# A change to a kernel

A Trainium2 kernel in raw Bass for eight cores. Each change is traced through the code before it is run; then its result is given, and at the end why.

## The inputs

The reference program's inputs, by name, type and shape, before any split over the cores:

~~~text
x: float32 [16, 128, 256]
ctx_2048: float32 [16, 128, 256]
mask_BxS2_bk0: bool [16, 128]
L0_attn_ln_g: float32 [256]
L0_attn_ln_b: float32 [256]
L0_attn_Wq: float32 [256, 256]
L0_attn_bq: float32 [256]
L0_attn_Wk: float32 [256, 256]
L0_attn_bk: float32 [256]
L0_attn_Wv: float32 [256, 256]
L0_attn_bv: float32 [256]
L0_attn_Wo: float32 [256, 256]
L0_attn_bo: float32 [256]
L0_xattn_norm_w: float32 [256]
L0_xattn_wq: float32 [256, 256]
L0_xattn_wk: float32 [256, 256]
L0_xattn_wv: float32 [256, 256]
L0_xattn_wo: float32 [256, 256]
L0_xattn_wg: float32 [256, 256]
L0_ffn_gate_w: float32 [8, 256]
L0_ffn_wd: float32 [8, 64, 256]
L0_ffn_bd: float32 [8, 64]
L0_ffn_wu: float32 [8, 256, 64]
L0_ffn_bu: float32 [8, 256]
L0_ffn_ws_d: float32 [64, 256]
L0_ffn_bs_d: float32 [64]
L0_ffn_ws_u: float32 [256, 64]
L0_ffn_bs_u: float32 [256]
~~~

## The kernel

This version passes the check below. Parts that the changes do not touch are left out, as marked.

~~~python
import concourse.bass as bass
from concourse import mybir
from contextlib import ExitStack
F32 = mybir.dt.float32
BF16 = mybir.dt.bfloat16
U8 = mybir.dt.uint8
ALU = mybir.AluOpType
ACT = mybir.ActivationFunctionType
AX = mybir.AxisListType
CORES = 8
BATCH = 16
NB = BATCH // CORES
P = 128
D = 256
KC = D // P
NH = 16
DH = D // NH
NR = 4
NJ = 2
HJ = NH // NJ
HP = HJ // 2
NE = 8
BD = 64
EC = NE * BD // P
HALF = KC * P
SCALE = DH ** -0.5
BIG = -1.0e30
EPS_LN = 1e-5
EPS_RMS = 1e-6
EPS_R = EPS_LN * EPS_RMS / (1.0 + EPS_RMS)
def decoder_layer(nc, x, ctx_in, mask_rows_in, mask_cols_in, cols_in, rows_in, wa_in, wo_a_in, wb_in, wdn_in,
                  wup_in, wsu_in, bsd_in, out):
    es = ExitStack()
    with es:
        def sb(name, shape, dt=F32):
            return es.enter_context(nc.sbuf_tensor(name, shape, dt))
        def sem(name):
            return es.enter_context(nc.semaphore(name))
        def each(name, shape, dt=F32):
            return [sb(f"{name}{b}", shape, dt) for b in range(NB)]
        def sems(names):
            return [[sem(f"{n}{b}") for b in range(NB)] for n in names.split()]
        identf = sb("identf", [P, P])
        identb = sb("identb", [P, P], BF16)
        ones = sb("ones", [P, P])
        warm_bf = sb("warm_bf", [P, P], BF16)
        neg_half = sb("neg_half", [P, 2])
        causal = sb("causal", [P, P], BF16)
        later = sb("later", [P, P], BF16)
        drop = sb("drop", [P, P], BF16)
        head_of = sb("head_of", [P, HP])
        head_row = sb("head_row", [P, HP, P], BF16)
        parity = sb("parity", [P, 2])
        wa = sb("wa", [P, 3, KC, D])
        wo_a = sb("wo_a", [P, KC, D])
        wb = sb("wb", [P, 5, KC, D])
        wdn = sb("wdn", [P, KC, NE * BD + BD + NE])
        wup = sb("wup", [P, EC, D])
        wsu = sb("wsu", [P, D])
        vecs = sb("vecs", [P, 5 * KC + EC])
        g_col, b_col, nw_col = (vecs[:, i * KC:(i + 1) * KC] for i in range(3))
        bq_col, bk_col = (vecs[:, i * KC:(i + 1) * KC] for i in range(3, 5))
        bd_col = vecs[:, 5 * KC:]
        nw_rms = sb("nw_rms", [P, KC])
        bsd_col = sb("bsd_col", [BD, 1])
        row_bc = sb("row_bc", [P, 3, D])
        mask_u8 = sb("mask_u8", [P, NB, P], U8)
        maskc_u8 = sb("maskc_u8", [P, NB], U8)
        mask_f = sb("mask_f", [P, NB, P])
        mask_any = sb("mask_any", [P, NB])
        none_valid = sb("none_valid", [P, NB])
        valid = sb("valid", [P, NB])
        counted = sb("counted", [P, NB])
        key_bias = sb("key_bias", [P, NB])
        mask_bf = sb("mask_bf", [P, NB, P], BF16)
        x_in, xn, x_bo = (each(n, [P, D]) for n in ("x_in", "xn", "x_bo"))
        c_t = sb("c_t", [P, NB, KC, P])
        t1, t2, t3 = (each(n, [P, KC, P]) for n in ("t1_", "t2_", "t3_"))
        q_a, q_b = (each(n, [P, KC, 2, P]) for n in ("q_a", "q_b"))
        k_a, k_b = (each(n, [P, KC, P]) for n in ("k_a", "k_b"))
        v_a, v_b = (each(n, [P, NH // 2, 3, DH]) for n in ("v_a", "v_b"))
        den_a = sb("den_a", [P, 3, DH])
        den_b = each("den_b", [P, 3, DH])
        nm = each("nm", [P, NR, 32], BF16)
        nmt = each("nmt", [P, P], BF16)
        e = each("e", [P, NR, KC, 2, P])
        rec = each("rec", [P, HALF])
        o_t = each("o_t", [P, KC, P])
        y_b, z_b, gate, x1, xr, x2, x2_b, o_out = (each(n, [P, D]) for n in (
            "y_b", "z_b", "gate", "x1_", "xr", "x2_", "x2_b", "o_out"))
        parts = sb("parts", [P, 4, NB, 12])
        mv_x, mv_a, mv_r, mv_b, mv_c = (each(n, [P, 2]) for n in ("mv_x", "mv_a", "mv_r", "mv_b", "mv_c"))
        rs_x, rs_a, rs_r, rs_b, rs_c = (each(n, [P, 1]) for n in ("rs_x", "rs_a", "rs_r", "rs_b", "rs_c"))
        warm = sb("warm", [P, 1])
        lg, top8, is_above, is_second, count, taken, chosen, share, comb = (
            each(n, [P, NE]) for n in "lg top8 is_above is_second count taken chosen share comb".split())
        middle, above = (each(n, [P, 1]) for n in ("middle", "above"))
        h, hc = (each(n, [P, EC, P]) for n in ("h", "hc"))
        hs = each("hs", [P, P])
        S = es.enter_context(nc.psum_tensor("S", [P, NR, KC, 2, P], F32))
        GA, GB = ([es.enter_context(nc.psum_tensor(f"{n}{b}", [P, 512], F32)) for b in range(NB)] for n in ("GA", "GB"))
        (vec_ld, mask_ld, c_ld, wq_ld, wk_ld, wv_ld, woa_ld, rows_ld, wkv_ld, wqg_ld, wob_ld, wdn_ld, wup_ld,
         wsu_ld, bsd_ld) = (sem(n) for n in "vec_ld mask_ld c_ld wq_ld wk_ld wv_ld woa_ld rows_ld wkv_ld wqg_ld "
                            "wob_ld wdn_ld wup_ld wsu_ld bsd_ld".split())
        x_ld, = sems("x_ld")
        out_st = sem("out_st")
        (warm_ok, fill_ok, ident_ok, pattern_ok, head_ok, rows_ok, keys_ok) = (
            sem(n) for n in "warm_ok fill_ok ident_ok pattern_ok head_ok rows_ok keys_ok".split())
        (max_mm, nm_ok, mt_mm, mt_sb, s_mm, e_ok, sum_mm, att_mm, o_ok, wo_mm) = sems(
            "max_mm nm_ok mt_mm mt_sb s_mm e_ok sum_mm att_mm o_ok wo_mm")
        (vex_ok, rsx_ok, xn_ok, xbo_ok, t1_mm, t1_sb, qa_mm, qa_sb, ka_mm, ka_sb, va_mm, vr_sb, va_sb, em_ok, ver_ok,
         rsr_ok, vea_ok, rsa_ok, rec_ok, xr_ok, x1_ok) = sems(
             "vex_ok rsx_ok xn_ok xbo_ok t1_mm t1_sb qa_mm qa_sb ka_mm ka_sb va_mm vr_sb va_sb em_ok ver_ok "
             "rsr_ok vea_ok rsa_ok rec_ok xr_ok x1_ok")
        (kb_mm, kb_sb, vb_mm, vb_sb, den_ok, t2_mm, t2_sb, qb_mm, qb_sb, gate_mm, gate_ok, veb_ok, rsb_ok, x2_ok,
         x2b_ok) = sems("kb_mm kb_sb vb_mm vb_sb den_ok t2_mm t2_sb qb_mm qb_sb gate_mm gate_ok veb_ok rsb_ok x2_ok x2b_ok")
        (t3_mm, t3_sb, lg_mm, lg_sb, mid_ok, share_ok, h_mm, h_ok, hs_mm, hs_ok, comb_ok, ct_mm, ct_sb, ce_mm, hc_ok,
         up_mm, vec_ok, rsc_ok, out_ok) = sems(
             "t3_mm t3_sb lg_mm lg_sb mid_ok share_ok h_mm h_ok hs_mm hs_ok comb_ok ct_mm ct_sb ce_mm hc_ok "
             "up_mm vec_ok rsc_ok out_ok")
        def job(n, j):
            return n * NJ + j + 1
        def chunks(t):
            return t.rearrange("p (c t) -> p c t", c=KC)
        def bank(r):
            return S[:, r, :, :, :].rearrange("p c a k -> p (c a k)")
        def up_bank(b):
            return (GA[0], bank(3))[b][:, 0:D]
        def spread_bank(b):
            return (GB[0], bank(1))[b]
        def turned(b):
            return GB[b][:, 0:P // 2].bitcast(BF16)
        def flat(t):
            return t.rearrange("p c t -> p (c t)")
        def pairs(t):
            return t.rearrange("p (h a d) -> p h a d", a=2, d=DH)
        block = es.enter_context(nc.Block())
        @block.sync
        def _(sp):
            def load(dst, src, loaded):
                sp.dma_start(dst, src).then_inc(loaded, 16)
            load(x_in[0][:, :], x[0], x_ld[0])
            load(wa[:, 0], wa_in[:, 0], wq_ld)
            load(x_in[1][:, :], x[1], x_ld[1])
            load(wa[:, 1], wa_in[:, 1], wk_ld)
            load(wa[:, 2], wa_in[:, 2], wv_ld)
            load(c_t[:, :, :, :], ctx_in, c_ld)
            load(wb[:, 2:4], wb_in[:, 2:4], wkv_ld)
            load(mask_u8[:, :, :].rearrange("p b k -> p (b k)"), mask_rows_in.to_broadcast([P, NB * P]), mask_ld)
            load(maskc_u8[:, :], mask_cols_in, mask_ld)
            load(wo_a[:, :, :], wo_a_in, woa_ld)
            load(row_bc[:, :, :].rearrange("p a n -> p (a n)"), rows_in.to_broadcast([P, 3 * D]), rows_ld)
            load(wb[:, 0:2], wb_in[:, 0:2], wqg_ld)
            load(wb[:, 4], wb_in[:, 4], wob_ld)
            load(wdn[:, :, :], wdn_in, wdn_ld)
            load(bsd_col[:, :], bsd_in, bsd_ld)
            load(wup[:, :, :], wup_in, wup_ld)
            load(wsu[:, :], wsu_in, wsu_ld)
            for b in range(NB):
                sp.wait_ge(out_ok[b], 1)
                sp.dma_start(out[b], o_out[b][:, :]).then_inc(out_st, 16)
            sp.wait_ge(out_st, 16 * NB)
        @block.gpsimd
        def _(pool):
            gp = nc.gpsimd
            def rstd(b, mv, rs, ve_ok, rs_ok):
                pool.wait_ge(ve_ok[b], 1)
                gp.tensor_tensor(rs[b][:, :], mv[b][:, 1:2], neg_half[:, 0:1], ALU.pow).then_inc(rs_ok[b], 1)
            def residual_a(b):
                if b == 0:
                    pool.wait_ge(rows_ld, 16)
                pool.wait_ge(xn_ok[b], 1)
                gp.tensor_tensor(x_bo[b][:, :], x_in[b][:, :], row_bc[:, 0, :], ALU.add).then_inc(xbo_ok[b], 1)
            def residual_c(b):
                pool.wait_ge(x2_ok[b], 1)
                gp.tensor_tensor(x2_b[b][:, :], x2[b][:, :], row_bc[:, 1, :], ALU.add).then_inc(x2b_ok[b], 1)
            def counted_keys(b):
                if b == 0:
                    pool.wait_ge(keys_ok, 1)
                gp.tensor_tensor(den_b[b][:, 0::2, :], den_a[:, 0::2, :],
                                 counted[:, b:b + 1].unsqueeze(1).to_broadcast([P, 2, DH]), ALU.mult).then_inc(den_ok[b], 1)
            def value_bias(b):
                if b == 0:
                    pool.wait_ge(rows_ld, 16)
                pool.wait_ge(vr_sb[b], 1)
                gp.tensor_tensor(v_a[b][:, :, 0::2, :], v_a[b][:, :, 0::2, :], pairs(row_bc[:, 2, :]), ALU.add).then_inc(va_sb[b], 1)
            def drop_later_keys(b):
                pool.wait_ge(e_ok[b], job(0, 0))
                weights = e[b][:, 0:2, :, :, :].rearrange("p r c a q -> p (r c a) q")
                gp.affine_select(out=weights, in_=weights, compare_op=ALU.is_ge, fill=0.0, base=0, pattern=[[0, HJ], [1, P]],
                                 channel_multiplier=-1).then_inc(em_ok[b], 1)
            gp.memset(identf[:, :], 0.0)
            gp.memset(identb[:, :], 0.0).then_inc(ident_ok, 1)
            pool.wait_ge(ident_ok, 1)
            for ident in (identf, identb):
                last = gp.affine_select(out=ident[:, :], in_=ident[:, :], compare_op=ALU.not_equal, fill=1.0,
                                        base=0, pattern=[[-1, P]], channel_multiplier=1)
            last.then_inc(ident_ok, 1)
            gp.memset(causal[:, :], 0.0)
            gp.memset(later[:, :], 0.0).then_inc(pattern_ok, 1)
            for b in range(NB):
                gp.memset(v_a[b][:, :, 1, :], 0.0)
                gp.memset(v_b[b][:, :, 1, :], 0.0)
                gp.memset(den_b[b][:, 1, :], 0.0).then_inc(den_ok[b], 1)
            pool.wait_ge(pattern_ok, 1)
            gp.affine_select(out=causal[:, :], in_=causal[:, :], compare_op=ALU.is_ge, fill=BIG,
                             base=0, pattern=[[-1, P]], channel_multiplier=1)
            gp.affine_select(out=later[:, :], in_=later[:, :], compare_op=ALU.is_ge, fill=BIG,
                             base=0, pattern=[[1, P]], channel_multiplier=-1).then_inc(pattern_ok, 1)
            pool.wait_ge(fill_ok, 1)
            rstd(0, mv_x, rs_x, vex_ok, rsx_ok)
            rstd(1, mv_x, rs_x, vex_ok, rsx_ok)
# ... lines 213 to 219 left out
            rstd(0, mv_a, rs_a, vea_ok, rsa_ok)
            drop_later_keys(1)
            rstd(1, mv_r, rs_r, ver_ok, rsr_ok)
            rstd(1, mv_a, rs_a, vea_ok, rsa_ok)
            counted_keys(1)
            rstd(0, mv_b, rs_b, veb_ok, rsb_ok)
            residual_c(0)
            rstd(1, mv_b, rs_b, veb_ok, rsb_ok)
            residual_c(1)
            rstd(0, mv_c, rs_c, vec_ok, rsc_ok)
            rstd(1, mv_c, rs_c, vec_ok, rsc_ok)
        @block.scalar
        def _(act):
            ac = nc.scalar
            act.dma_start(vecs[:, :], cols_in).then_inc(vec_ld, 16)
            act.wait_ge(fill_ok, 1)
            ac.activation(warm[:, :], neg_half[:, 0:1], ACT.Exp)
            act.wait_ge(head_ok, 1)
            ac.activation(head_row[:, :, :], head_of[:, :].unsqueeze(2).to_broadcast([P, HP, P]), ACT.Copy).then_inc(rows_ok, 1)
            act.wait_ge(vec_ld, 16)
            def normed_a(b):
                act.wait_ge(t1_mm[b], 1)
                ac.activation(t1[b][:, 0, :], GA[b][:, 0:P], ACT.Identity, scale=g_col[:, 0:1],
                              bias=b_col[:, 0:1]).then_inc(t1_sb[b], 1)
            def keys_a(b):
                act.wait_ge(ka_mm[b], 1)
                for c in range(KC):
                    last = ac.activation(k_a[b][:, c, :], GA[b][:, c * P:(c + 1) * P], ACT.Identity, bias=bk_col[:, c:c + 1])
                last.then_inc(ka_sb[b], 1)
            def values_a(b):
                act.wait_ge(va_mm[b], 1)
                ac.activation(v_a[b][:, :, 0::2, :], pairs(GA[b][:, 0:D]), ACT.Copy).then_inc(vr_sb[b], 1)
            def values_b(b):
                if b == 0:
                    act.wait_ge(keys_ok, 1)
                act.wait_ge(vb_mm[b], 1)
                ac.activation(v_b[b][:, :, 0::2, :], pairs(GA[b][:, 0:D]), ACT.Copy,
                              scale=valid[:, b:b + 1]).then_inc(vb_sb[b], 1)
            def keys_b(b):
                act.wait_ge(kb_mm[b], 1)
                ac.activation(flat(k_b[b][:, :, :]), GA[b][:, 0:HALF], ACT.Copy).then_inc(kb_sb[b], 1)
            def turned_maxima(n, b):
                act.wait_ge(mt_mm[b], n + 1)
                ac.activation(nmt[b][:, :], turned(b), ACT.Copy).then_inc(mt_sb[b], 1)
            def weights(n, b, j):
                act.wait_ge(s_mm[b], n + 1)
                ac.activation(e[b][:, 2 * j:2 * j + 2, :, :, :].rearrange("p r c a q -> p (r c a q)"),
                              S[:, 2 * j:2 * j + 2, :, :, :].rearrange("p r c a q -> p (r c a q)"), ACT.Exp,
                              scale=SCALE, bias=(0.0, key_bias[:, b:b + 1])[n]).then_inc(e_ok[b], 1)
            def gate_b(b):
                act.wait_ge(gate_mm[b], 1)
                ac.activation(gate[b][:, :], GA[b][:, 0:D], ACT.Tanh, scale=0.5).then_inc(gate_ok[b], 1)
            def share_of_two(b):
                act.wait_ge(mid_ok[b], 1)
                ac.activation(share[b][:, :], lg[b][:, :], ACT.Tanh, bias=middle[b][:, :]).then_inc(share_ok[b], 1)
            def turned_weights(b):
                act.wait_ge(ct_mm[b], 1)
                ac.activation(hs[b][BD:BD + NE, :], bank(2)[0:NE, 0:P], ACT.Copy).then_inc(ct_sb[b], 1)
            def turned_x2():
                act.wait_ge(t3_mm[1], 1)
                ac.activation(t3[1][:, 0, :], GA[1][:, 0:P], ACT.Copy).then_inc(t3_sb[1], 1)
            def shared_inner(b):
                if b == 0:
                    act.wait_ge(bsd_ld, 16)
                act.wait_ge(hs_mm[b], 1)
                ac.activation(hs[b][0:BD, :], GB[b][0:BD, 0:P], ACT.Gelu, bias=bsd_col[:, :]).then_inc(hs_ok[b], 1)
            def inner(b):
                act.wait_ge(h_mm[b], 1)
                for j in range(EC):
                    last = ac.activation(h[b][:, j, :], GA[b][:, j * P:(j + 1) * P], ACT.Gelu, bias=bd_col[:, j:j + 1])
                last.then_inc(h_ok[b], 1)
            def last_weights():
                weights(1, 1, 1)
                ac.activation(warm[:, :], neg_half[:, 0:1], ACT.Gelu)
# ... lines 294 to 327 left out
        def _(dve):
            v = nc.vector
            def statistics(b, i, y):
                v.bn_stats(parts[:, i, b, 0:6], y)
                dve.drain()
            def gathered(b, i, mv, ve_ok):
                v.bn_aggr(mv[b][:, :], parts[:, i, b, 0:9 + 3 * (i == 1)]).then_inc(ve_ok[b], 1)
            def normed(dst, y, mv, rs):
                return v.tensor_scalar(dst, y, mv[:, 0:1], rs[:, 0:1], ALU.subtract, ALU.mult)
            def statistics_x(b):
                dve.wait_ge(x_ld[b], 16)
                statistics(b, 0, x_in[b][:, :])
                gathered(b, 0, mv_x, vex_ok)
            def norm_x(b):
                dve.wait_ge(rsx_ok[b], 1)
                normed(xn[b][:, :], x_in[b][:, :], mv_x[b], rs_x[b]).then_inc(xn_ok[b], 1)
            def normed_a(b):
                dve.wait_ge(t1_mm[b], 1)
                v.tensor_scalar(t1[b][:, 1, :], GB[b][:, 0:P], g_col[:, 1:2], b_col[:, 1:2], ALU.mult,
                                ALU.add).then_inc(t1_sb[b], 1)
            def queries_a(b):
                dve.wait_ge(qa_mm[b], 1)
                for c in range(KC):
                    last = v.scalar_tensor_tensor(out=q_a[b][:, c, :, :],
                                                  in0=GB[b][:, c * P:(c + 1) * P].unsqueeze(1).to_broadcast([P, 2, P]),
                                                  scalar=bq_col[:, c:c + 1], in1=parity[:, :].unsqueeze(2).to_broadcast([P, 2, P]),
                                                  op0=ALU.add, op1=ALU.mult)
                last.then_inc(qa_sb[b], 1)
            def normed_b(b):
                dve.wait_ge(t2_mm[b], 1)
                v.tensor_tensor(t2[b][:, :, :], chunks(GB[b][:, 0:HALF]), nw_rms[:, :].unsqueeze(2).to_broadcast([P, KC, P]),
                                ALU.mult).then_inc(t2_sb[b], 1)
            def queries_b(b):
                dve.wait_ge(qb_mm[b], 1)
                for a in range(2):
                    last = v.tensor_scalar(q_b[b][:, :, a, :], chunks(GB[b][:, 0:HALF]), parity[:, a:a + 1], None, ALU.mult)
                last.then_inc(qb_sb[b], 1)
            def maxima(n, b):
                dve.wait_ge(max_mm[b], n + 1)
                v.tensor_reduce(nm[b][:, :, 0:HP], S[:, :, :, :, :].rearrange("p r c a k -> p r (c a) k"),
                                op=ALU.max, axis=AX.X, negate=True).then_inc(nm_ok[b], 1)
            def attended(n, b):
                dve.wait_ge(sum_mm[b], n + 1)
                v.reciprocal(rec[b][:, :], GA[b][:, 0:HALF]).then_inc(rec_ok[b], 1)
                dve.drain()
                dve.wait_ge(att_mm[b], n + 1)
                v.tensor_tensor(flat(o_t[b][:, :, :]), GB[b][:, 0:HALF], rec[b][:, :], ALU.mult).then_inc(o_ok[b], 1)
            def statistics_a(b):
                dve.wait_ge(wo_mm[b], 1)
                statistics(b, 1, GA[b][:, 0:D])
                v.bn_aggr(mv_r[b][:, :], parts[:, 1, b, 0:9]).then_inc(ver_ok[b], 1)
                gathered(b, 1, mv_a, vea_ok)
            def norm_a(b):
                dve.wait_ge(rsr_ok[b], 1)
                normed(xr[b][:, :], GA[b][:, 0:D], mv_r[b], rs_r[b]).then_inc(xr_ok[b], 1)
                dve.wait_ge(rsa_ok[b], 1)
                normed(x1[b][:, :], GA[b][:, 0:D], mv_a[b], rs_a[b]).then_inc(x1_ok[b], 1)
            def add_b(b):
                dve.wait_ge(gate_ok[b], 1)
                dve.wait_ge(wo_mm[b], 2)
                v.scalar_tensor_tensor(out=z_b[b][:, :], in0=gate[b][:, :], scalar=1.0, in1=GB[b][:, 0:D],
                                       op0=ALU.add, op1=ALU.mult)
                dve.drain()
                v.scalar_tensor_tensor(out=y_b[b][:, :], in0=z_b[b][:, :], scalar=0.5, in1=x1[b][:, :],
                                       op0=ALU.mult, op1=ALU.add)
                dve.drain()
                statistics(b, 2, y_b[b][:, :])
                gathered(b, 2, mv_b, veb_ok)
            def norm_b(b):
                dve.wait_ge(rsb_ok[b], 1)
                normed(x2[b][:, :], y_b[b][:, :], mv_b[b], rs_b[b]).then_inc(x2_ok[b], 1)
            def turned_x2(b):
                dve.wait_ge(t3_mm[b], 1)
                if b == 0:
                    v.tensor_copy(t3[b][:, 0, :], GA[b][:, 0:P]).then_inc(t3_sb[b], 1)
                v.tensor_copy(t3[b][:, 1, :], GB[b][:, 0:P]).then_inc(t3_sb[b], 1)
            def router(b):
                dve.wait_ge(lg_mm[b], 1)
# ... lines 406 to 410 left out
                v.scalar_tensor_tensor(out=middle[b][:, :], in0=largest, scalar=second, in1=neg_half[:, 0:1],
                                       op0=ALU.add, op1=ALU.mult).then_inc(mid_ok[b], 1)
                v.tensor_scalar(is_second[b][:, :], lg[b][:, :], second, 0.5, ALU.is_equal, ALU.mult)
                v.tensor_scalar(above[b][:, :], largest, second, 0.5, ALU.is_gt, ALU.mult)
# ... lines 415 to 422 left out
            def router_weights(b):
                dve.drain()
                dve.wait_ge(share_ok[b], 1)
                v.scalar_tensor_tensor(out=comb[b][:, :], in0=share[b][:, :], scalar=1.0, in1=chosen[b][:, :],
                                       op0=ALU.add, op1=ALU.mult).then_inc(comb_ok[b], 1)
            def weighted(b):
                dve.wait_ge(h_ok[b], 1)
                dve.wait_ge(ce_mm[b], 1)
                for half in range(2):
                    v.tensor_tensor(flat(hc[b][:, 2 * half:2 * half + 2, :]), flat(h[b][:, 2 * half:2 * half + 2, :]),
                                    spread_bank(b)[:, 2 * half * P:(2 * half + 2) * P], ALU.mult).then_inc(hc_ok[b], 1)
            def statistics_c(b):
                dve.wait_ge(up_mm[b], 1)
                statistics(b, 3, up_bank(b))
                gathered(b, 3, mv_c, vec_ok)
            def norm_c(b):
                dve.wait_ge(rsc_ok[b], 1)
                normed(o_out[b][:, :], up_bank(b), mv_c[b], rs_c[b]).then_inc(out_ok[b], 1)
            def masks():
                dve.wait_ge(mask_ld, 32)
                v.tensor_copy(mask_f[:, :, :], mask_u8[:, :, :])
                v.tensor_copy(valid[:, :], maskc_u8[:, :])
                dve.drain()
                v.tensor_reduce(mask_any[:, :], mask_f[:, :, :], op=ALU.max, axis=AX.X)
                dve.drain()
                v.tensor_scalar(none_valid[:, :], mask_any[:, :], -1.0, 1.0, ALU.mult, ALU.add)
                dve.drain()
                v.tensor_tensor(counted[:, :], valid[:, :], none_valid[:, :], ALU.max)
                for b in range(NB):
                    v.tensor_scalar(mask_bf[:, b, :], mask_f[:, b, :], none_valid[:, b:b + 1], 1.0, ALU.max, ALU.subtract)
                dve.drain()
                v.tensor_scalar(key_bias[:, :], counted[:, :], -BIG, BIG, ALU.mult, ALU.add).then_inc(keys_ok, 1)
            def norm_weight():
                dve.wait_ge(vec_ld, 16)
                v.tensor_scalar(nw_rms[:, :], nw_col, (1.0 + EPS_RMS) ** -0.5, None, ALU.mult)
            v.memset(warm_bf[:, :], 1.0).then_inc(warm_ok, 1)
            v.memset(parts[:, :, :, :], 0.0)
            v.memset(neg_half[:, :], -0.5)
            v.memset(ones[:, :], 1.0)
            v.memset(den_a[:, 0::2, :], 1.0)
            v.memset(den_a[:, 1, :], 0.0)
            dve.drain()
            for i in (0, 2, 3):
                v.memset(parts[:, i, :, 8:9], D * EPS_LN)
            v.memset(parts[:, 1, :, 8:9], D * EPS_R)
            v.memset(parts[:, 1, :, 11:12], D * (EPS_LN - EPS_R))
            for b in range(NB):
                v.memset(nm[b][:, :, :], 0.0)
                last = v.memset(hs[b][:, :], 0.0)
            last.then_inc(fill_ok, 1)
            dve.wait_ge(ident_ok, 2)
            v.reduce_sum(head_of[:, :], identf[:, :].rearrange("p (r h) -> p h r", h=32)[:, 0:HP, :],
                         axis=AX.X).then_inc(head_ok, 1)
            v.reduce_sum(parity[:, :], identf[:, :].rearrange("p (r a d) -> p a r d", a=2, d=DH), axis=AX.XY)
            v.memset(drop[:, :], -BIG / 32).then_inc(fill_ok, 1)
            statistics_x(0)
            norm_x(0)
            norm_weight()
            statistics_x(1)
            normed_a(0)
            norm_x(1)
            normed_a(1)
            queries_a(0)
            maxima(0, 0)
            queries_a(1)
            masks()
            attended(0, 0)
            maxima(0, 1)
            statistics_a(0)
            norm_a(0)
            normed_b(0)
            queries_b(0)
# ... lines 495 to 520 left out
        def _(pe):
            mm = nc.tensor.matmul
            def project_t(dst, w, src, m):
                for k in range(KC):
                    last = mm(dst, w[:, k, m * P:(m + 1) * P], src[:, k, :], start=(k == 0), stop=(k == KC - 1))
                return last
            def project(dst, src, w):
                for k in range(KC):
                    last = mm(dst, src[:, k, :], w[:, k, :], start=(k == 0), stop=(k == KC - 1))
                return last
            def turn(banks, src):
                for k, dst in enumerate(banks):
                    last = nc.tensor.transpose(dst[:, 0:P], src[:, k * P:(k + 1) * P], identf[:, :])
                return last
            def high(t):
                return t.bitcast(BF16)[:, 1::2]
            def keep_clock(r, n):
                for _ in range(n):
                    mm(bank(r).rearrange("p (n k) -> p n k", k=P), warm_bf[:, :],
                       warm_bf[:, :].unsqueeze(1).to_broadcast([P, 4, P]), start=True, stop=True)
            def turn_x(b):
                pe.wait_ge(xn_ok[b], 1)
                turn((GA[b], GB[b]), xn[b]).then_inc(t1_mm[b], 1)
            def query_a(b):
                pe.wait_ge(t1_sb[b], 2)
                if b == 0:
                    pe.wait_ge(wq_ld, 16)
                for c in range(KC):
                    last = project_t(GB[b][:, c * P:(c + 1) * P], wa[:, 0], t1[b], c)
                last.then_inc(qa_mm[b], 1)
            def key_a(b):
                if b == 0:
                    pe.wait_ge(wk_ld, 16)
                for c in range(KC):
                    last = project_t(GA[b][:, c * P:(c + 1) * P], wa[:, 1], t1[b], c)
                last.then_inc(ka_mm[b], 1)
            def value_a(b):
                pe.wait_ge(ka_sb[b], 1)
                if b == 0:
                    pe.wait_ge(wv_ld, 16)
                project(GA[b][:, 0:D], t1[b], wa[:, 2]).then_inc(va_mm[b], 1)
            def high_products(q, k):
                for c in range(KC):
                    for a in range(2):
                        for r in range(NR):
                            g = slice(32 * r, 32 * r + 32)
                            last = mm(S[:, r, c, a, :], high(q[g, c, a, :]), high(k[g, c, :]),
                                      start=False, stop=True, skip_group_check=True)
                return last
            def every_head(r):
                return S[:, r, :, :, :].rearrange("p c a k -> p (c a) k")
            def causal_a(b):
                if b == 0:
                    pe.wait_ge(pattern_ok, 2)
                for r in range(NR):
                    if b == 1 and r % 2 == 0:
                        pe.wait_ge(e_ok[0], job(0, r // 2))
                    mm(every_head(r), identb[:, :], causal[:, :].unsqueeze(1).to_broadcast([P, 4, P]), start=True, stop=False,
                       skip_group_check=True)
            def maxima_a(b):
                pe.wait_ge(qa_sb[b], 1)
                pe.wait_ge(ka_sb[b], 1)
                high_products(q_a[b], k_a[b]).then_inc(max_mm[b], 1)
            def turn_maxima(n, b):
                pe.wait_ge(nm_ok[b], n + 1)
                if n == 1:
                    pe.wait_ge(qb_sb[b], 1)
                nc.tensor.transpose(turned(b), nm[b][:, :, :].rearrange("p r h -> p (r h)"), identb[:, :]).then_inc(mt_mm[b], 1)
            def scores(n, b):
                q, k = ((q_a, k_a), (q_b, k_b))[n]
# ... lines 591 to 601 left out
                if n == 0 and b == 0:
                    pe.wait_ge(rows_ok, 1)
                for h in range(HP):
                    for r in range(NR):
# ... lines 606 to 623 left out
            def attend_a(b):
                pe.wait_ge(em_ok[b], 1)
                pe.wait_ge(e_ok[b], job(0, 1))
                pe.wait_ge(den_ok[b], 1)
                pe.wait_ge(va_sb[b], 1)
                pe.wait_ge(vb_sb[b], 1)
                attend(0, b)
            def residual_a(b):
                pe.wait_ge(xbo_ok[b], 1)
                pe.wait_ge(rec_ok[b], 1)
                mm(GA[b][:, 0:D], identf[:, :], x_bo[b][:, :], start=True, stop=False)
            def out_a(b):
                pe.wait_ge(o_ok[b], 1)
                for k in range(KC):
                    last = mm(GA[b][:, 0:D], o_t[b][:, k, :], wo_a[:, k, :], start=False, stop=(k == KC - 1))
                last.then_inc(wo_mm[b], 1)
            def key_b(b):
                if b == 0:
                    pe.wait_ge(wkv_ld, 16)
                    pe.wait_ge(c_ld, 16)
                pe.wait_ge(vr_sb[b], 1)
                for c in range(KC):
                    last = project_t(GA[b][:, c * P:(c + 1) * P], wb[:, 2], c_t[:, b], c)
                last.then_inc(kb_mm[b], 1)
            def value_b(b):
                pe.wait_ge(kb_sb[b], 1)
                project(GA[b][:, 0:D], c_t[:, b], wb[:, 3]).then_inc(vb_mm[b], 1)
            def turn_xr(b):
                pe.wait_ge(xr_ok[b], 1)
                turn((GB[b][:, 0:P], GB[b][:, P:2 * P]), xr[b]).then_inc(t2_mm[b], 1)
            def query_b(b):
                if b == 0:
                    pe.wait_ge(wqg_ld, 16)
                pe.wait_ge(t2_sb[b], 1)
                for c in range(KC):
                    last = project_t(GB[b][:, c * P:(c + 1) * P], wb[:, 0], t2[b], c)
                last.then_inc(qb_mm[b], 1)
            def gate_b(b):
                pe.wait_ge(x1_ok[b], 1)
                project(GA[b][:, 0:D], t2[b], wb[:, 1]).then_inc(gate_mm[b], 1)
            def masked_b(b):
                if b == 0:
                    pe.wait_ge(keys_ok, 1)
                    pe.wait_ge(fill_ok, 2)
                pe.wait_ge(e_ok[1 - b], job(b, NJ - 1))
                for r in range(NR):
                    g = slice(32 * r, 32 * r + 32)
                    mm(every_head(r), drop[g, :], mask_bf[g, b, :].unsqueeze(1).to_broadcast([32, 4, P]), start=True, stop=False,
                       skip_group_check=True)
            def maxima_b(b):
                pe.wait_ge(qb_sb[b], 1)
                pe.wait_ge(kb_sb[b], 1)
                high_products(q_b[b], k_b[b]).then_inc(max_mm[b], 1)
            def attend_b(b):
                pe.wait_ge(e_ok[b], job(1, NJ - 1))
                pe.wait_ge(den_ok[b], 2)
                pe.wait_ge(gate_ok[b], 1)
                attend(1, b)
            def out_b(b):
                if b == 0:
                    pe.wait_ge(wob_ld, 16)
                pe.wait_ge(o_ok[b], 2)
                project(GB[b][:, 0:D], o_t[b], wb[:, 4]).then_inc(wo_mm[b], 1)
            def turn_x2(b):
                pe.wait_ge(x2_ok[b], 1)
                turn((GA[b], GB[b]), x2[b]).then_inc(t3_mm[b], 1)
            def logits(b):
                if b == 0:
                    pe.wait_ge(wdn_ld, 16)
                    pe.wait_ge(e_ok[1], job(1, 0))
                else:
                    pe.wait_ge(lg_sb[0], 1)
                pe.wait_ge(t3_sb[b], 2)
                project(bank(1)[:, 0:NE], t3[b], wdn[:, :, NE * BD + BD:]).then_inc(lg_mm[b], 1)
            def down(b, part):
                for j in part:
                    for k in range(KC):
                        last = mm(GA[b][:, j * P:(j + 1) * P], wdn[:, k, j * P:(j + 1) * P], t3[b][:, k, :],
                                  start=(k == 0), stop=(k == KC - 1))
                if j == EC - 1:
                    last.then_inc(h_mm[b], 1)
            def shared_down(b):
                for k in range(KC):
                    last = mm(GB[b][0:BD, 0:P], wdn[:, k, NE * BD:NE * BD + BD], t3[b][:, k, :],
                              start=(k == 0), stop=(k == KC - 1))
                last.then_inc(hs_mm[b], 1)
            def spread(b):
                if b == 0:
                    pe.wait_ge(hs_ok[0], 1)
                    pe.wait_ge(e_ok[1], job(1, 1))
                pe.wait_ge(comb_ok[b], 1)
                for n in range(NE):
                    j, rows = n // 2, slice(n % 2 * BD, n % 2 * BD + BD)
                    last = mm(spread_bank(b)[rows, j * P:(j + 1) * P], comb[b][:, n:n + 1].to_broadcast([P, BD]), identf[:, :],
                              start=True, stop=True)
                last.then_inc(ce_mm[b], 1)
            def turn_comb(b):
                if b == 0:
                    pe.wait_ge(e_ok[1], job(1, 1))
                else:
                    pe.wait_ge(ct_sb[0], 1)
                pe.wait_ge(comb_ok[b], 1)
                nc.tensor.transpose(bank(2)[0:NE, 0:P], comb[b][:, :], identf[:, :]).then_inc(ct_mm[b], 1)
            def up_shared(b):
                if b == 0:
                    pe.wait_ge(wsu_ld, 16)
                pe.wait_ge(ct_sb[b], 1)
                pe.wait_ge(hs_ok[b], 1)
                mm(up_bank(b), hs[b][:, :], wsu[:, :], start=False, stop=False)
            def residual_c(b):
                pe.wait_ge(x2b_ok[b], 1)
                if b == 0:
                    pe.wait_ge(h_ok[0], 1)
                mm(up_bank(b), identf[:, :], x2_b[b][:, :], start=True, stop=False)
            def up(b, j):
                if b == 0:
                    pe.wait_ge(wup_ld, 16)
                pe.wait_ge(hc_ok[b], j // 2 + 1)
                last = mm(up_bank(b), hc[b][:, j, :], wup[:, j, :], start=False, stop=(j == EC - 1))
                if j == EC - 1:
                    last.then_inc(up_mm[b], 1)
            pe.wait_ge(warm_ok, 1)
            keep_clock(3, 10)
            keep_clock(3, 2)
            causal_a(0)
            pe.wait_ge(ident_ok, 2)
            turn_x(0)
            query_a(0)
            turn_x(1)
            key_a(0)
            query_a(1)
            maxima_a(0)
            value_a(0)
            key_a(1)
# ... lines 758 to 817 left out
def kernel(x, ctx_2048, mask_BxS2_bk0, L0_attn_ln_g, L0_attn_ln_b, L0_attn_Wq, L0_attn_bq, L0_attn_Wk,
# ... lines 819 to 824 left out
    A = np.asarray
    def k_rows(*ws):
        w = np.concatenate(ws, axis=1)
        return w.reshape(-1, P, w.shape[1]).transpose(1, 0, 2)
    def matrices(*ws):
        return np.stack([k_rows(w) for w in ws], axis=1)
    def columns(*vs):
        return np.concatenate([A(v).reshape(-1, P) for v in vs]).T
    wd, wu, mask = A(L0_ffn_wd), A(L0_ffn_wu), A(mask_BxS2_bk0)
    split = [
        ("x", A(x).reshape(CORES, NB, P, D)),
        ("ctx", A(ctx_2048).reshape(CORES, NB, P, KC, P).transpose(0, 4, 1, 3, 2)),
        ("mask_rows", mask.reshape(CORES, 1, NB * P)),
        ("mask_cols", mask.reshape(CORES, NB, P).transpose(0, 2, 1)),
    ]
    repeated = [
        ("vectors", columns(L0_attn_ln_g, L0_attn_ln_b, L0_xattn_norm_w, L0_attn_bq, L0_attn_bk, L0_ffn_bd)),
        ("rows", np.concatenate([A(L0_attn_bo), A(L0_ffn_bs_u), A(L0_attn_bv)])[None]),
        ("wa", matrices(A(L0_attn_Wq), A(L0_attn_Wk), A(L0_attn_Wv))),
        ("wo_a", k_rows(A(L0_attn_Wo))),
        ("wb", matrices(A(L0_xattn_wq).T, A(L0_xattn_wg).T, A(L0_xattn_wk).T, A(L0_xattn_wv).T, A(L0_xattn_wo).T)),
        ("wdn", k_rows(wd.reshape(-1, D).T, A(L0_ffn_ws_d).T, A(L0_ffn_gate_w).T)),
        ("wup", k_rows(wu.transpose(0, 2, 1).reshape(-1, D))),
        ("wsu", np.concatenate([A(L0_ffn_ws_u).T, A(L0_ffn_bu), np.zeros((P - BD - NE, D), np.float32)])),
        ("bsd", A(L0_ffn_bs_d)[:, None]),
    ]
    nc = bacc.Bacc("TRN2", target_bir_lowering=False, num_devices=CORES)
    in_maps, args = [{} for _ in range(CORES)], []
    for name, a in split + repeated:
        own = [np.ascontiguousarray(part) for part in a] if name in dict(split) else [np.ascontiguousarray(a)] * CORES
        for in_map, part in zip(in_maps, own):
            in_map[f"in_{name}"] = part
        args.append(nc.dram_tensor(f"in_{name}", own[0].shape, mybir.dt.from_np(own[0].dtype), kind="ExternalInput").ap())
    out = nc.dram_tensor("out", (NB, P, D), F32, kind="ExternalOutput").ap()
# ... lines 859 to 862 left out
~~~

## The check

Each version is built for the chip and then run in the instruction-level simulator with its race detector on. The run must end, and the outputs must be finite and agree with the reference within bounds. A version can fail by a data race, a semaphore race, a deadlock, NaN or inf, wrong values, a read of memory that it has not written, or a refusal by the build. The simulator fills memory that was never written with NaN and refuses most reads of bytes that still belong to an earlier tile. The race detector takes semaphore waits and drains, with what follows from them, as order. Queue order serves between TensorE's matmuls and transposes, except in the row-tile case below; on another engine it does not order a compute instruction's write after an earlier compute instruction's read, whatever the distance. It also counts as data races, when nothing orders them, two engines on one PSUM bank and 32-partition quadrant, reads included; two matmuls from different row tiles of one tiling mode into one bank and quadrant; and two Pool instructions in which different Q7 cores both read or both write the same 16 partitions, the cores being counted from each operand's start partition. A wait on an engine's compute instruction covers its earlier compute instructions. Most reads of SBUF or PSUM bytes last written under another tensor's name are refused, padding included.

## Change 1, to the kernel above

~~~diff
--- before.py
+++ after.py
@@ -28,7 +28,7 @@
 EPS_LN = 1e-5
 EPS_RMS = 1e-6
 EPS_R = EPS_LN * EPS_RMS / (1.0 + EPS_RMS)
-def decoder_layer(nc, x, ctx_in, mask_rows_in, mask_cols_in, cols_in, rows_in, wa_in, wo_a_in, wb_in, wdn_in,
+def decoder_layer(nc, x, ctx_in, mask_in, cols_in, rows_in, wa_in, wo_a_in, wb_in, wdn_in,
                   wup_in, wsu_in, bsd_in, out):
     es = ExitStack()
     with es:
@@ -47,7 +47,6 @@
         neg_half = sb("neg_half", [P, 2])
         causal = sb("causal", [P, P], BF16)
         later = sb("later", [P, P], BF16)
-        drop = sb("drop", [P, P], BF16)
         head_of = sb("head_of", [P, HP])
         head_row = sb("head_row", [P, HP, P], BF16)
         parity = sb("parity", [P, 2])
@@ -63,16 +62,16 @@
         bd_col = vecs[:, 5 * KC:]
         nw_rms = sb("nw_rms", [P, KC])
         bsd_col = sb("bsd_col", [BD, 1])
-        row_bc = sb("row_bc", [P, 3, D])
-        mask_u8 = sb("mask_u8", [P, NB, P], U8)
-        maskc_u8 = sb("maskc_u8", [P, NB], U8)
-        mask_f = sb("mask_f", [P, NB, P])
-        mask_any = sb("mask_any", [P, NB])
-        none_valid = sb("none_valid", [P, NB])
+        row_bc = sb("row_bc", [P, 2, D])
+        mask_u8 = sb("mask_u8", [P, P], U8)
+        mask_f = sb("mask_f", [P, P])
+        mask_any = sb("mask_any", [P, 1])
+        none_valid = sb("none_valid", [P, 1])
+        mask_rows = sb("mask_rows", [P, 2, P], BF16)
         valid = sb("valid", [P, NB])
         counted = sb("counted", [P, NB])
         key_bias = sb("key_bias", [P, NB])
-        mask_bf = sb("mask_bf", [P, NB, P], BF16)
+        mask_bf = sb("mask_bf", [P, P], BF16)
         x_in, xn, x_bo = (each(n, [P, D]) for n in ("x_in", "xn", "x_bo"))
         c_t = sb("c_t", [P, NB, KC, P])
         t1, t2, t3 = (each(n, [P, KC, P]) for n in ("t1_", "t2_", "t3_"))
@@ -86,8 +85,8 @@
         e = each("e", [P, NR, KC, 2, P])
         rec = each("rec", [P, HALF])
         o_t = each("o_t", [P, KC, P])
-        y_b, z_b, gate, x1, xr, x2, x2_b, o_out = (each(n, [P, D]) for n in (
-            "y_b", "z_b", "gate", "x1_", "xr", "x2_", "x2_b", "o_out"))
+        y_b, z_b, gate, x1, xr, x2, o_out = (each(n, [P, D]) for n in (
+            "y_b", "z_b", "gate", "x1_", "xr", "x2_", "o_out"))
         parts = sb("parts", [P, 4, NB, 12])
         mv_x, mv_a, mv_r, mv_b, mv_c = (each(n, [P, 2]) for n in ("mv_x", "mv_a", "mv_r", "mv_b", "mv_c"))
         rs_x, rs_a, rs_r, rs_b, rs_c = (each(n, [P, 1]) for n in ("rs_x", "rs_a", "rs_r", "rs_b", "rs_c"))
@@ -104,16 +103,16 @@
                             "wob_ld wdn_ld wup_ld wsu_ld bsd_ld".split())
         x_ld, = sems("x_ld")
         out_st = sem("out_st")
-        (warm_ok, fill_ok, ident_ok, pattern_ok, head_ok, rows_ok, keys_ok) = (
-            sem(n) for n in "warm_ok fill_ok ident_ok pattern_ok head_ok rows_ok keys_ok".split())
+        (warm_ok, clear_ok, fill_ok, ident_ok, pattern_ok, head_ok, rows_ok, mask_ok, cols_mm, keys_ok) = (
+            sem(n) for n in "warm_ok clear_ok fill_ok ident_ok pattern_ok head_ok rows_ok mask_ok cols_mm keys_ok".split())
         (max_mm, nm_ok, mt_mm, mt_sb, s_mm, e_ok, sum_mm, att_mm, o_ok, wo_mm) = sems(
             "max_mm nm_ok mt_mm mt_sb s_mm e_ok sum_mm att_mm o_ok wo_mm")
         (vex_ok, rsx_ok, xn_ok, xbo_ok, t1_mm, t1_sb, qa_mm, qa_sb, ka_mm, ka_sb, va_mm, vr_sb, va_sb, em_ok, ver_ok,
          rsr_ok, vea_ok, rsa_ok, rec_ok, xr_ok, x1_ok) = sems(
              "vex_ok rsx_ok xn_ok xbo_ok t1_mm t1_sb qa_mm qa_sb ka_mm ka_sb va_mm vr_sb va_sb em_ok ver_ok "
              "rsr_ok vea_ok rsa_ok rec_ok xr_ok x1_ok")
-        (kb_mm, kb_sb, vb_mm, vb_sb, den_ok, t2_mm, t2_sb, qb_mm, qb_sb, gate_mm, gate_ok, veb_ok, rsb_ok, x2_ok,
-         x2b_ok) = sems("kb_mm kb_sb vb_mm vb_sb den_ok t2_mm t2_sb qb_mm qb_sb gate_mm gate_ok veb_ok rsb_ok x2_ok x2b_ok")
+        (kb_mm, kb_sb, vb_mm, vb_sb, den_ok, t2_mm, t2_sb, qb_mm, qb_sb, gate_mm, gate_ok, veb_ok, rsb_ok, x2_ok) = sems(
+            "kb_mm kb_sb vb_mm vb_sb den_ok t2_mm t2_sb qb_mm qb_sb gate_mm gate_ok veb_ok rsb_ok x2_ok")
         (t3_mm, t3_sb, lg_mm, lg_sb, mid_ok, share_ok, h_mm, h_ok, hs_mm, hs_ok, comb_ok, ct_mm, ct_sb, ce_mm, hc_ok,
          up_mm, vec_ok, rsc_ok, out_ok) = sems(
              "t3_mm t3_sb lg_mm lg_sb mid_ok share_ok h_mm h_ok hs_mm hs_ok comb_ok ct_mm ct_sb ce_mm hc_ok "
@@ -144,12 +143,10 @@
             load(x_in[1][:, :], x[1], x_ld[1])
             load(wa[:, 1], wa_in[:, 1], wk_ld)
             load(wa[:, 2], wa_in[:, 2], wv_ld)
+            load(row_bc[:, :, :].rearrange("p a n -> p (a n)"), rows_in.to_broadcast([P, 2 * D]), rows_ld)
             load(c_t[:, :, :, :], ctx_in, c_ld)
             load(wb[:, 2:4], wb_in[:, 2:4], wkv_ld)
-            load(mask_u8[:, :, :].rearrange("p b k -> p (b k)"), mask_rows_in.to_broadcast([P, NB * P]), mask_ld)
-            load(maskc_u8[:, :], mask_cols_in, mask_ld)
             load(wo_a[:, :, :], wo_a_in, woa_ld)
-            load(row_bc[:, :, :].rearrange("p a n -> p (a n)"), rows_in.to_broadcast([P, 3 * D]), rows_ld)
             load(wb[:, 0:2], wb_in[:, 0:2], wqg_ld)
             load(wb[:, 4], wb_in[:, 4], wob_ld)
             load(wdn[:, :, :], wdn_in, wdn_ld)
@@ -171,9 +168,6 @@
                     pool.wait_ge(rows_ld, 16)
                 pool.wait_ge(xn_ok[b], 1)
                 gp.tensor_tensor(x_bo[b][:, :], x_in[b][:, :], row_bc[:, 0, :], ALU.add).then_inc(xbo_ok[b], 1)
-            def residual_c(b):
-                pool.wait_ge(x2_ok[b], 1)
-                gp.tensor_tensor(x2_b[b][:, :], x2[b][:, :], row_bc[:, 1, :], ALU.add).then_inc(x2b_ok[b], 1)
             def counted_keys(b):
                 if b == 0:
                     pool.wait_ge(keys_ok, 1)
@@ -183,7 +177,7 @@
                 if b == 0:
                     pool.wait_ge(rows_ld, 16)
                 pool.wait_ge(vr_sb[b], 1)
-                gp.tensor_tensor(v_a[b][:, :, 0::2, :], v_a[b][:, :, 0::2, :], pairs(row_bc[:, 2, :]), ALU.add).then_inc(va_sb[b], 1)
+                gp.tensor_tensor(v_a[b][:, :, 0::2, :], v_a[b][:, :, 0::2, :], pairs(row_bc[:, 1, :]), ALU.add).then_inc(va_sb[b], 1)
             def drop_later_keys(b):
                 pool.wait_ge(e_ok[b], job(0, 0))
                 weights = e[b][:, 0:2, :, :, :].rearrange("p r c a q -> p (r c a) q")
@@ -223,15 +217,16 @@
             rstd(1, mv_a, rs_a, vea_ok, rsa_ok)
             counted_keys(1)
             rstd(0, mv_b, rs_b, veb_ok, rsb_ok)
-            residual_c(0)
             rstd(1, mv_b, rs_b, veb_ok, rsb_ok)
-            residual_c(1)
             rstd(0, mv_c, rs_c, vec_ok, rsc_ok)
             rstd(1, mv_c, rs_c, vec_ok, rsc_ok)
         @block.scalar
         def _(act):
             ac = nc.scalar
             act.dma_start(vecs[:, :], cols_in).then_inc(vec_ld, 16)
+            act.wait_ge(clear_ok, 1)
+            for r in range(NR):
+                act.dma_start(mask_u8[32 * r:32 * r + NB, :], mask_in).then_inc(mask_ld, 16)
             act.wait_ge(fill_ok, 1)
             ac.activation(warm[:, :], neg_half[:, 0:1], ACT.Exp)
             act.wait_ge(head_ok, 1)
@@ -439,23 +434,27 @@
                 dve.wait_ge(rsc_ok[b], 1)
                 normed(o_out[b][:, :], up_bank(b), mv_c[b], rs_c[b]).then_inc(out_ok[b], 1)
             def masks():
-                dve.wait_ge(mask_ld, 32)
-                v.tensor_copy(mask_f[:, :, :], mask_u8[:, :, :])
-                v.tensor_copy(valid[:, :], maskc_u8[:, :])
-                dve.drain()
-                v.tensor_reduce(mask_any[:, :], mask_f[:, :, :], op=ALU.max, axis=AX.X)
+                dve.wait_ge(mask_ld, 16 * NR)
+                v.tensor_copy(mask_f[:, :], mask_u8[:, :])
+                v.tensor_copy(mask_rows[:, 0, :], mask_u8[:, :])
+                dve.drain()
+                v.tensor_reduce(mask_any[:, :], mask_f[:, :], op=ALU.max, axis=AX.X)
                 dve.drain()
                 v.tensor_scalar(none_valid[:, :], mask_any[:, :], -1.0, 1.0, ALU.mult, ALU.add)
                 dve.drain()
-                v.tensor_tensor(counted[:, :], valid[:, :], none_valid[:, :], ALU.max)
-                for b in range(NB):
-                    v.tensor_scalar(mask_bf[:, b, :], mask_f[:, b, :], none_valid[:, b:b + 1], 1.0, ALU.max, ALU.subtract)
-                dve.drain()
-                v.tensor_scalar(key_bias[:, :], counted[:, :], -BIG, BIG, ALU.mult, ALU.add).then_inc(keys_ok, 1)
+                v.tensor_scalar(mask_rows[:, 1, :], mask_f[:, :], none_valid[:, :], None, ALU.max)
+                dve.drain()
+                v.tensor_scalar(mask_bf[:, :], mask_rows[:, 1, :], 1.0, -BIG, ALU.subtract, ALU.mult).then_inc(mask_ok, 1)
+            def mask_columns():
+                dve.wait_ge(cols_mm, 1)
+                v.tensor_copy(valid[:, :], GB[1][:, 0:NB])
+                v.tensor_copy(counted[:, :], GB[1][:, NB:2 * NB])
+                v.tensor_scalar(key_bias[:, :], GB[1][:, NB:2 * NB], 1.0, -BIG, ALU.subtract, ALU.mult).then_inc(keys_ok, 1)
             def norm_weight():
                 dve.wait_ge(vec_ld, 16)
                 v.tensor_scalar(nw_rms[:, :], nw_col, (1.0 + EPS_RMS) ** -0.5, None, ALU.mult)
             v.memset(warm_bf[:, :], 1.0).then_inc(warm_ok, 1)
+            v.memset(mask_u8[:, :], 0).then_inc(clear_ok, 1)
             v.memset(parts[:, :, :, :], 0.0)
             v.memset(neg_half[:, :], -0.5)
             v.memset(ones[:, :], 1.0)
@@ -468,24 +467,24 @@
             v.memset(parts[:, 1, :, 11:12], D * (EPS_LN - EPS_R))
             for b in range(NB):
                 v.memset(nm[b][:, :, :], 0.0)
-                last = v.memset(hs[b][:, :], 0.0)
+                last = v.memset(hs[b][:, :], 1.0)
             last.then_inc(fill_ok, 1)
             dve.wait_ge(ident_ok, 2)
             v.reduce_sum(head_of[:, :], identf[:, :].rearrange("p (r h) -> p h r", h=32)[:, 0:HP, :],
                          axis=AX.X).then_inc(head_ok, 1)
             v.reduce_sum(parity[:, :], identf[:, :].rearrange("p (r a d) -> p a r d", a=2, d=DH), axis=AX.XY)
-            v.memset(drop[:, :], -BIG / 32).then_inc(fill_ok, 1)
             statistics_x(0)
             norm_x(0)
+            masks()
             norm_weight()
             statistics_x(1)
             normed_a(0)
+            mask_columns()
             norm_x(1)
             normed_a(1)
             queries_a(0)
             maxima(0, 0)
             queries_a(1)
-            masks()
             attended(0, 0)
             maxima(0, 1)
             statistics_a(0)
@@ -539,8 +538,15 @@
                     mm(bank(r).rearrange("p (n k) -> p n k", k=P), warm_bf[:, :],
                        warm_bf[:, :].unsqueeze(1).to_broadcast([P, 4, P]), start=True, stop=True)
             def turn_x(b):
+                if b == 1:
+                    pe.wait_ge(keys_ok, 1)
                 pe.wait_ge(xn_ok[b], 1)
                 turn((GA[b], GB[b]), xn[b]).then_inc(t1_mm[b], 1)
+            def mask_columns():
+                pe.wait_ge(mask_ok, 1)
+                for i in range(2):
+                    last = mm(GB[1][:, i * NB:(i + 1) * NB], mask_rows[0:32, i, :], identb[0:32, 0:NB], start=True, stop=True)
+                last.then_inc(cols_mm, 1)
             def query_a(b):
                 pe.wait_ge(t1_sb[b], 2)
                 if b == 0:
@@ -633,6 +639,8 @@
                 pe.wait_ge(rec_ok[b], 1)
                 mm(GA[b][:, 0:D], identf[:, :], x_bo[b][:, :], start=True, stop=False)
             def out_a(b):
+                if b == 0:
+                    pe.wait_ge(woa_ld, 16)
                 pe.wait_ge(o_ok[b], 1)
                 for k in range(KC):
                     last = mm(GA[b][:, 0:D], o_t[b][:, k, :], wo_a[:, k, :], start=False, stop=(k == KC - 1))
@@ -663,12 +671,12 @@
                 project(GA[b][:, 0:D], t2[b], wb[:, 1]).then_inc(gate_mm[b], 1)
             def masked_b(b):
                 if b == 0:
-                    pe.wait_ge(keys_ok, 1)
-                    pe.wait_ge(fill_ok, 2)
+                    pe.wait_ge(mask_ok, 1)
+                    pe.wait_ge(rows_ok, 1)
                 pe.wait_ge(e_ok[1 - b], job(b, NJ - 1))
                 for r in range(NR):
                     g = slice(32 * r, 32 * r + 32)
-                    mm(every_head(r), drop[g, :], mask_bf[g, b, :].unsqueeze(1).to_broadcast([32, 4, P]), start=True, stop=False,
+                    mm(every_head(r), head_row[g, b, :], mask_bf[g, :].unsqueeze(1).to_broadcast([32, 4, P]), start=True, stop=False,
                        skip_group_check=True)
             def maxima_b(b):
                 pe.wait_ge(qb_sb[b], 1)
@@ -731,10 +739,9 @@
                 pe.wait_ge(hs_ok[b], 1)
                 mm(up_bank(b), hs[b][:, :], wsu[:, :], start=False, stop=False)
             def residual_c(b):
-                pe.wait_ge(x2b_ok[b], 1)
                 if b == 0:
                     pe.wait_ge(h_ok[0], 1)
-                mm(up_bank(b), identf[:, :], x2_b[b][:, :], start=True, stop=False)
+                mm(up_bank(b), identf[:, :], x2[b][:, :], start=True, stop=False)
             def up(b, j):
                 if b == 0:
                     pe.wait_ge(wup_ld, 16)
@@ -748,6 +755,7 @@
             causal_a(0)
             pe.wait_ge(ident_ok, 2)
             turn_x(0)
+            mask_columns()
             query_a(0)
             turn_x(1)
             key_a(0)
@@ -834,18 +842,17 @@
     split = [
         ("x", A(x).reshape(CORES, NB, P, D)),
         ("ctx", A(ctx_2048).reshape(CORES, NB, P, KC, P).transpose(0, 4, 1, 3, 2)),
-        ("mask_rows", mask.reshape(CORES, 1, NB * P)),
-        ("mask_cols", mask.reshape(CORES, NB, P).transpose(0, 2, 1)),
+        ("mask", mask.reshape(CORES, NB, P)),
     ]
     repeated = [
         ("vectors", columns(L0_attn_ln_g, L0_attn_ln_b, L0_xattn_norm_w, L0_attn_bq, L0_attn_bk, L0_ffn_bd)),
-        ("rows", np.concatenate([A(L0_attn_bo), A(L0_ffn_bs_u), A(L0_attn_bv)])[None]),
+        ("rows", np.concatenate([A(L0_attn_bo), A(L0_attn_bv)])[None]),
         ("wa", matrices(A(L0_attn_Wq), A(L0_attn_Wk), A(L0_attn_Wv))),
         ("wo_a", k_rows(A(L0_attn_Wo))),
         ("wb", matrices(A(L0_xattn_wq).T, A(L0_xattn_wg).T, A(L0_xattn_wk).T, A(L0_xattn_wv).T, A(L0_xattn_wo).T)),
         ("wdn", k_rows(wd.reshape(-1, D).T, A(L0_ffn_ws_d).T, A(L0_ffn_gate_w).T)),
         ("wup", k_rows(wu.transpose(0, 2, 1).reshape(-1, D))),
-        ("wsu", np.concatenate([A(L0_ffn_ws_u).T, A(L0_ffn_bu), np.zeros((P - BD - NE, D), np.float32)])),
+        ("wsu", np.concatenate([A(L0_ffn_ws_u).T, A(L0_ffn_bu), A(L0_ffn_bs_u)[None], np.zeros((P - BD - NE - 1, D), np.float32)])),
         ("bsd", A(L0_ffn_bs_d)[:, None]),
     ]
     nc = bacc.Bacc("TRN2", target_bir_lowering=False, num_devices=CORES)
~~~

### Trace

1. The diff in order.
   - Signature: `mask_in` replaces the row and column mask inputs.
   - SBUF: `drop`, `maskc_u8` and `x2_b` go. `mask_rows` [P,2,P] BF16 arrives, the mask buffers lose their NB dimension and `row_bc` has two rows.
   - Semaphores: `clear_ok`, `mask_ok` and `cols_mm` arrive, and `x2b_ok` goes.
   - SP: the rows load moves before `c_t`, and both mask loads go.
   - Pool: `residual_c` goes, and `value_bias` reads `row_bc[:, 1, :]`.
   - ACT: four mask DMAs after `clear_ok`.
   - DVE: `masks()` is rewritten and moved, `mask_columns()` reads `GB[1]`, `hs` is filled with 1.0, and `fill_ok` loses its second increment.
   - PE: `mask_columns()` writes `GB[1]`, `turn_x(1)` waits `keys_ok`, `out_a(0)` waits `woa_ld`, `masked_b` uses `head_row`, and `residual_c` reads `x2`.
   - Host: one mask array, two rows, and `bs_u` in `wsu`.

2. Mask load. DVE runs `v.memset(mask_u8[:, :], 0).then_inc(clear_ok, 1)`, and ACT waits `clear_ok` >= 1 before its DMAs. For r = 0, 1, 3 the destinations are partitions 0:2, 32:34, 96:98, each [2,128] bytes from `mask_in` [2,128]. Could `mask_ld` be met early? Four increments of 16 make 64, and `dve.wait_ge(mask_ld, 16 * NR)` asks for 64, so every engine of every DMA has posted. The Trainium skill's DMA page says that only the full count means landed, and this is the full count. The memset filled the other partitions, so no NaN is read.

3. `masks()`. `mask_f` and `mask_rows[:, 0]` are written, then a drain, then the maximum, a drain, `none_valid`, a drain, `mask_rows[:, 1]`, a drain, and `mask_bf`. Every dependent read has a drain before it. On partition 0 with some valid key, `none_valid` = 0, plane 1 equals the mask, and `mask_bf` is 0 or (0-1)*1e30 = -1e30. With no valid key, `none_valid` = 1, plane 1 is all ones and the bias is 0. On partition 5 the bytes are 0, plane 1 is 1 and `mask_bf` is 0. `mask_ok` sits on the last instruction and covers both planes.

4. PE `mask_columns`. Operands: `mask_rows[0:32, i, :]` gives K=32, M=128, and `identb[0:32, 0:2]` gives N=2, both BF16, with fp32 output in PSUM. For i=0 the output is `GB[1][:, 0:2]`, with out[k,b] = `mask_rows[b,0,k]`; for i=1 it is columns 2:4 from plane 1. Do the ones in rows 2..31 of plane 1 leak in? `identb[0:32, 0:2]` is zero in those rows, so they do not. The second `start=True` clears only written-bits of the bank and leaves the data in columns 0:2, as the PSUM page states. Both matmuls are in row tile 0, so no two row tiles meet. `identb` is complete, since `ident_ok` >= 2 was awaited before `turn_x(0)`.

5. Does anything share `GB[1]` with the column reads? Earlier PE work touches bank 3, the S banks, `GA[0]` and `GB[0]`. DVE waits `cols_mm` >= 1 and then reads three times, with `keys_ok` on the last. PE's next write to `GB[1]` is in `turn_x(1)`, which has `if b == 1: pe.wait_ge(keys_ok, 1)`. `query_a(0)` between them writes `GB[0]`. The bank is handed over by semaphores both ways.

6. Can the new waits form a cycle? DVE order: `norm_x(0)`, `masks`, `norm_weight`, `statistics_x(1)`, `normed_a(0)`, `mask_columns`, `norm_x(1)`. PE order: `turn_x(0)`, `mask_columns`, `query_a(0)`, `turn_x(1)`.
   - PE `turn_x(0)` needs `xn_ok[0]`, issued before `masks`.
   - PE `mask_columns` needs `mask_ok`, which depends only on DMAs and `clear_ok`.
   - DVE `normed_a(0)` needs `t1_mm[0]`, already produced by then, and `cols_mm` needs `mask_ok`.
   - ACT's `clear_ok` wait precedes its `fill_ok` wait, and the second DVE instruction raises it.

   The order is acyclic.

7. Consumers of the columns. `valid`, `counted` and `key_bias` are written before or with `keys_ok`. ACT `values_b(0)` and Pool `counted_keys(0)` wait on it. `key_bias` is (1-1)*1e30 = 0 or -1e30, matching the old formula. `counted` was max(valid, none_valid), which is plane 1 transposed.

8. `masked_b`. `head_of[p,h]` sums `identf[p, 32r+h]`, so it is 1 where p mod 32 = h. For b=1, r=3, `head_row[96:128, 1, :]` is 1 only on partition 97, and the product is `mask_bf[97, k]`, batch 1's mask. For b=0, r=0 it is partition 0. Zero times a finite number adds 0. The former value was 32 * (1e30/32) * (-1), the same apart from rounding. Row tile r writes bank r only. `mask_ok` and `rows_ok` cover both operands. The removed `fill_ok` >= 2 guarded `drop`, which is gone, and the other printed waits ask for 1.

9. Moving the rows load. Which reads leaned on its later place? `wo_a` had no wait printed in `out_a`; it was issued before the rows load that `x_bo` waits for. Now `out_a(0)` has `pe.wait_ge(woa_ld, 16)`, ahead of the first use. `c_t`, `wb[:, 2:4]`, `wqg`, `wob`, `wdn`, `wup`, `wsu` and `bsd` have waits of their own at first use. The host sends [1, 512], the DMA broadcasts 2*D = 512, and index 1 is `bv`.

10. `bs_u` through `wsu`. The rows are 64 + 8 + 1 + 55 = 128. `hs` row 72 stays 1.0: ACT overwrites 0:64 and 64:72 only. Rows 73..127 hold 1.0 against zero weights. So the sum gains exactly `bs_u`. The fill is ordered before ACT by `fill_ok`.

11. `residual_c` on PE without `x2b_ok`. Who orders DVE's write of `x2[b]` before this read? For b=0, `h_ok[0]` follows `h_mm[0]`, `down(0)`, `t3[0]` and so `x2_ok[0]`. For b=1 no wait remains inside. `turn_x2(1)` waits `x2_ok[1]` earlier on the PE queue if it stands before `residual_c(1)`. Those call sites are in lines left out, so this place is not decided by what is printed. The same order would also cover bank 3: `x2_ok[1]` follows `att_mm` of the second attention, which follows `e_ok[1]` = 4, ACT's last read of that bank. No later write to `x2` is printed.

12. Left-out lines of `attend`, `scores` and `kernel` hold nothing that the diff changes; their uses of removed names cannot be checked. The positional argument order x, ctx, mask, vectors, rows matches the signature.

13. Every printed place closes except the call position of `residual_c(1)`, which would matter only if it stood ahead of `turn_x2(1)`. The riskiest new access is the use of `GB[1]` for mask columns, closed by `pe.wait_ge(keys_ok, 1)` in `turn_x(1)`. The forecast is a pass, with a data race on `x2[1]` or bank 3 as the remaining doubt.

Verdict before the run: it passes the check (chance of passing: 84 in 100).

### Result

The version passed the check.

## Why change 1 passed

A near version failed with a data race:

~~~text
RaceCondition: Single-core race (core 0)
READ(wo_a) without proper synchronization with prior op WRITE(wo_a) that updates woa_ld to 16, but this READ only waited on woa_ld >= 0. The prior op is SDMA packets on HWDGE queue of SP (qSPDynamicHW) engines 0,1,2,3,4,5,6,7,8,9,10,11,12,13,14,15 (#8 on engine 0).
Prior Instruction I-60 :  SP DMACopy out=[dt.float32@wo_a_set:[[512, 128], [1, 512]]] in=[dt.float32@in_wo_a_set:[[512, 128], [1, 512]]] queue=qSPDynamicHW mode=Copy oob_is_err=True cce_op=AluOpType.bypass single_packet=False ant_dge_precooked=True  update:S[woa_ld]+=16
[cut]
~~~

From that version to this one:

~~~diff
--- before.py
+++ after.py
@@ -640,4 +640,6 @@
                 mm(GA[b][:, 0:D], identf[:, :], x_bo[b][:, :], start=True, stop=False)
             def out_a(b):
+                if b == 0:
+                    pe.wait_ge(woa_ld, 16)
                 pe.wait_ge(o_ok[b], 1)
                 for k in range(KC):
~~~

The place that could most easily have broken is the first read of `wo_a`. Before the change, SP issued `load(wo_a[:, :, :], wo_a_in, woa_ld)` and then the rows load, and no printed line of `out_a` waits for `woa_ld`. One printed cover there is indirect: `residual_a` on PE waits `xbo_ok`, which Pool raises after `pool.wait_ge(rows_ld, 16)`, a load issued later on the same SP queue. That the detector accepted this chain is likely; left-out lines could hold another wait.

The change issues the rows load before `c_t`, so `rows_ld` reaching 16 no longer says anything about `wo_a`. The inserted `pe.wait_ge(woa_ld, 16)` under `if b == 0` in `out_a` takes over, and batch 1 follows on the same PE queue. The near version lacks exactly those two lines, and its message names the pair: the `wo_a` load that brings `woa_ld` to 16, and a read that "only waited on woa_ld >= 0".

The rule is from the message, and the Trainium skill's DMA page agrees: only the full completion count shows that data landed. By that page, completion is not FIFO per issuing engine in general. On the same SP queue, a later DMA's full count covers an earlier load where the later DMA uses every SDMA engine that the earlier one used. Both loads here span 128 partitions, so the old cover held through that property and through the issue order, which the change reversed.

On a chip. No chip run of this version is shown, and a pass in the simulator leaves that open.

The trace in hindsight. Step 9 decided it: it saw that `wo_a` had leaned on the rows load and named the new wait. Step 2 is true but lists only three destinations: `for r in range(NR)` has four trips, r = 2 goes to partitions 64:66, and the step's own sum of 64 counts all four. Step 6 is false in saying that `mask_ok` "depends only on DMAs and `clear_ok`": `masks` also stands behind `norm_x(0)` on the DVE queue, which waits for `rsx_ok[0]` from Pool. That wait does not depend on PE's `mask_columns`, so the order is still acyclic. Step 8 stands in "the other printed waits ask for 1": the remaining printed `fill_ok` waits, on Pool and ACT, do ask for 1. Step 11 left the place of `residual_c(1)` open because the calls are left out; the pass settles that the detector found it ordered. Step 12 also rested on left-out lines.

To carry over. When a change moves a DMA load earlier in its queue, list each buffer whose reader waited only on that load's semaphore, and check that each such reader now waits for its own load's full count.
